# A change to a kernel

A Trainium2 kernel in raw Bass. Each change is traced through the code before it is run; then its result is given, and at the end why.

## The inputs

The reference program's inputs, by name, type and shape:

~~~text
x: float32 [2, 512, 128]
cond_1024: float32 [2, 128]
mask_BxS_bk0: bool [2, 512]
L0_cond_wi: float32 [128, 128]
L0_cond_ni: float32 [128]
L0_cond_wf: float32 [128, 128]
L0_cond_nf: float32 [128]
L0_cond_wg: float32 [128, 128]
L0_cond_ng: float32 [128]
L0_cond_wo: float32 [128, 128]
L0_cond_no_: float32 [128]
L0_cond_gn: float32 [128]
L0_cond_wm1: float32 [1024, 128]
L0_cond_nm1: float32 [128]
L0_cond_wm2: float32 [128, 512]
L0_cond_nm2: float32 [512]
L0_cond_wa0: float32 [128, 128]
L0_cond_na0: float32 [128]
L0_cond_wa1: float32 [1152, 128]
L0_cond_na1: float32 [128]
L0_cond_wa2: float32 [128, 576]
L0_cond_na2: float32 [576]
L0_cond_wa3: float32 [768, 128]
L0_cond_ba3: float32 [768]
L0_cond_na3: float32 [128]
L0_cond_wr: float32 [768]
L0_cond_wa4: float32 [768, 768]
L0_cond_ba4: float32 [768]
L0_cond_na4: float32 [768]
L1_cond_w_qkv: float32 [128, 384]
L1_cond_w_proj: float32 [128, 128]
L1_cond_b_proj: float32 [128]
L1_cond_w_fc1: float32 [128, 512]
L1_cond_b_fc1: float32 [512]
L1_cond_w_fc2: float32 [512, 128]
L1_cond_b_fc2: float32 [128]
L1_cond_w_ada: float32 [128, 768]
L1_cond_b_ada: float32 [768]
L2_cond_ada_w: float32 [128, 384]
L2_cond_ada_b: float32 [384]
L2_cond_ssm_w1: float32 [128, 128]
L2_cond_ssm_b1: float32 [128]
L2_cond_ssm_w2: float32 [128, 128]
L2_cond_ssm_b2: float32 [128]
L2_cond_bwd_w1: float32 [128, 128]
L2_cond_bwd_b1: float32 [128]
L2_cond_bwd_w2: float32 [128, 128]
L2_cond_bwd_b2: float32 [128]
L2_cond_ffada_w: float32 [128, 384]
L2_cond_ffada_b: float32 [384]
L2_cond_ff_w1: float32 [128, 256]
L2_cond_ff_b1: float32 [256]
L2_cond_ff_w2: float32 [256, 128]
L2_cond_ff_b2: float32 [128]
L3_cond_Wqkv: float32 [128, 384]
L3_cond_Wproj: float32 [128, 128]
L3_cond_bproj: float32 [128]
L3_cond_W1: float32 [128, 512]
L3_cond_b1: float32 [512]
L3_cond_W2: float32 [512, 128]
L3_cond_b2: float32 [128]
L3_cond_g1: float32 [128]
L3_cond_be1: float32 [128]
L3_cond_g2: float32 [128]
L3_cond_be2: float32 [128]
L3_cond_Wada: float32 [128, 768]
L3_cond_bada: float32 [768]
~~~

## The kernel

This version passes the check below. Parts that the changes do not touch are left out, as marked.

~~~python
import concourse.bass as bass
from concourse import mybir
from contextlib import ExitStack
F32, BF16, U8 = mybir.dt.float32, mybir.dt.bfloat16, mybir.dt.uint8
ACT = mybir.ActivationFunctionType
ALU = mybir.AluOpType
AX = mybir.AxisListType
B, S, D = 2, 512, 128
TB = S // 128
NH, HD = 16, D // 16
HG = 4
ADA = 576
ADC = 5
OUT6 = 6 * D
MAGIC = 12582912.0
SCALE = float(HD) ** -0.5
NEG = -1.0e30
PIECES = (0, 0, 0, 1, 1, 2)
PIECES_K = (0, 1, 2, 0, 1, 0)
KROWS = HD * len(PIECES)
MROW = 96
WA_N = (D, 2 * ADA, ADC * D, OUT6, 6 * OUT6)
WA_AT = (0, D, D + 2 * ADA, D + 2 * ADA + ADC * D, D + 2 * ADA + ADC * D + OUT6)
# ... lines 24 to 28 left out
ROWA = {"na0": 0, "na1": 128, "na2": 256, "na3": 832, "ba3": 960, "wr": 1728, "ba4": 2496, "na4": 3264}
ROWA_N = 4032
ATT_W = {"ada": 0, "qkv": 768, "proj": 1152, "fc1": 1280, "fc2": 1792}
ATT_WN = 2304
L2_W = {"ada": 0, "w1": 768, "w2": 1024, "f1": 1280, "f2": 1536}
L2_WN = 1792
COL = {"ada1": 0, "ada2": 4, "ada3": 8, "b1_1": 12, "b1_2a": 16, "b1_2f": 18, "b1_3": 20, "g1": 24, "be1": 25, "g2": 26, "be2": 27, "c": 28}
COL_N = 30
ROWG_N = 13 * D
def build(nc, x_in, out, wa_in, w0_in, w1_in, w2_in, w3_in, row0_in, rowa_in, rowg_in, col_in, mask_in, c_in, ident_in,
          cmask_in, inv_in, sel_in, fill_in):
    with ExitStack() as ctx:
        def sb(name, shape, dt=F32):
            return ctx.enter_context(nc.sbuf_tensor(name, shape, dt))
        sems = {}
        def sem(name):
            if name not in sems:
                sems[name] = ctx.enter_context(nc.semaphore(name))
            return sems[name]
# ... lines 48 to 51 left out
        QZ = big[:, 0:NH * B * S].rearrange("p (b h t) -> p h b t", h=NH, b=B)
        KZ = big[:, NH * B * S:].rearrange("p (b h t) -> p h b t", h=NH, b=B)
# ... lines 54 to 80 left out
        PS = [ctx.enter_context(nc.psum_tensor(f"ps{i}", [128, 512], F32)) for i in range(2)]
        E = [ctx.enter_context(nc.psum_tensor(f"pe{i}", [128, 2, 512], F32)) for i in range(2)]
        PS += [E[0][:, 0, :], E[0][:, 1, :], E[1][:, 0, :], E[1][:, 1, :]]
        PS += [ctx.enter_context(nc.psum_tensor(f"ps{i}", [128, 512], F32)) for i in range(6, 8)]
# ... lines 85 to 113 left out
        WG1_AT = (0, 128, 640, 896, 1152, 1280)
        WG0 = ((w1, ATT_W["proj"]), (w1, ATT_W["fc2"]), (w2, L2_W["w2"]), (w2, L2_W["f2"]), (w3, ATT_W["proj"]),
               (w3, ATT_W["fc2"]))
        def gated_w(n, b, c):
            w, at = WG0[n] if b == 0 else (wg1, WG1_AT[n])
            return w[:, at + c * D:at + (c + 1) * D]
        def gate_bias(n, b):
            return gbc[:, n // 2, b, n % 2]
        spl = tern[:, 0:6 * B * S].rearrange("p (k i b t) -> p k i b t", k=2, i=3, b=B)
        resid = tern[:, 6 * B * S:6 * B * S + 4 * S].bitcast(F32).rearrange("p (k t) -> p k t", k=2)
        V = [scr[:, 4096 + 2048 * b:6144 + 2048 * b].rearrange("p (t h e) -> p t h e", t=TB, h=NH) for b in range(B)]
        P = scr[:, 0:2 * HG * S].rearrange("p (i h t) -> p i h t", i=2, h=HG)
# ... lines 126 to 134 left out
        block = ctx.enter_context(nc.Block())
        def chained(eng, name):
            count = [0]
            def link(ins):
                count[0] += 1
                ins.then_inc(sem(name), 1)
                eng.wait_ge(sem(name), count[0])
            return link
        def tiles(b):
            return range(TB * b, TB * b + TB)
        def bt(b):
            return slice(TB * b, TB * b + TB)
        def wide(ap, n=TB):
            return ap.rearrange("p (o k) -> p o k", o=1).broadcast_to([128, n, ap.shape[1]])
        def per_token(ap, k=D):
            return ap.rearrange("p (t o) -> p t o", o=1).broadcast_to([128, ap.shape[1], k])
        def bank3(i):
            return bank[i].rearrange("p (t d) -> p t d", d=D)
        PARTS = ([(4, wa_f, WA_AT[4] + i * 1152, 1152, WA_AT[4] + i * 1152) for i in range(4)]
                 + [(5 + j, w0_f, W0_AT[j], W0_N[j], NWA + W0_AT[j]) for j in range(6)])
        LAYERS = {1: (w1, ATT_W), 2: (w2, L2_W), 3: (w3, ATT_W)}
        NORMS = [(1, 0, 1e-5), (1, 2, 1e-5), (2, 0, 1e-6), (2, 2, 1e-6), (3, 0, 1e-5), (3, 2, 1e-5)]
        MLPS = {1: dict(w=w1, at=ATT_W["fc1"], n=4, bias=COL["b1_1"], func=ACT.Gelu),
                2: dict(w=w2, at=L2_W["w1"], n=2, bias=COL["b1_2a"], func=ACT.Gelu),
                3: dict(w=w2, at=L2_W["f1"], n=2, bias=COL["b1_2f"], func=ACT.Gelu_apprx_tanh),
                5: dict(w=w3, at=ATT_W["fc1"], n=4, bias=COL["b1_3"], func=ACT.Gelu)}
        SEQ = ((0, "att", 1), (1, "mlp", 1), (2, "mlp", 2), (3, "mlp", 3), (4, "att", 3), (5, "mlp", 5))
        def max_steps(causal):
            steps = []
            for qt in range(TB):
                w = 128 * (qt + 1) if causal else S
                hb = max(1, 512 // w) if causal else 1
                hb = 2 if hb == 3 else min(hb, HG)
                for h in range(0, HG, hb):
                    steps.append((qt, list(range(h, min(h + hb, HG))), w))
            return steps
        START = {16: {0: ("v",), 1: ("q_high",), 3: ("k_high",), 4: ("low",)}, 11: {0: ("v", "q_high", "k_high", "low")}}
        OUTSIDE = ("v", "q_high", "k_high", "low", "norm")
        LAG = 2
        EARLY = {50: "o_turn", 53: "proj", 59: "n_turn"}
        COPIED, MODULATED = 52, 61
        TURNS = [(n, b) for n, _, _ in SEQ for b in range(B) if b or n not in (1, 5)]
        MLP_NO = {n: i for i, n in enumerate(MLPS)}
        TURN_BANK, QK_BANKS, V_BANKS = 4, (2, 3, 6, 2), (5, 3)
        RING = (0, 1, 7)
        def schedule(n):
            maxima = [("max", u, i) for u in range(8) for i in range(n)]
            at, slots = 0, [[]]
            def advance(to):
                nonlocal at
                while at < min(to, len(maxima)):
                    slots[-1] += [(item, 1) for item in START[n].get(at, ())]
                    slots[-1].append(maxima[at])
                    at += 1
                    if at > n and at % n == LAG:
                        slots[-1].append(("parts", at // n - 1))
            ahead = n + n // 2
            first = 2 * n
            advance(min(first, ahead))
            last = 8 * (len(maxima) - ahead + 0) // n
            for s in range(64):
                slots.append([])
                advance(min(ahead + ((s + 1) * n + 7) // 8 - (0 if s >= 39 else 0), first + (s + 1) * n // 5))
                if s == last + 1:
                    slots[-1].append(("parts", 7))
                if s >= 8 and s % 8 == 5:
                    slots[-1].append(("out", s // 8 - 1))
                if s in EARLY:
                    slots[-1].append((EARLY[s], 0))
            slots.append([("out", 7), ("o_turn", 1), ("proj", 1), ("norm", 1)])
            return slots
        def ring_place(n_max, item):
            ring_items = [x for slot in schedule(n_max) for x in slot if x[0] not in OUTSIDE]
            return ring_items.index(item)
        @block.sync
        def _(sp):
            def load(dst, src, name):
                sp.dma_start(dst, src).then_inc(sem(name), 16)
            load(crow[:], c_in, "ld_cond")
            load(rowa, rowa_in, "ld_cond")
            load(col[:], col_in, "ld_col")
            load(inv[:], inv_in, "ld_const")
            load(sel[:], sel_in, "ld_const")
            load(ident[:], ident_in, "ld_const")
            load(cmask[:], cmask_in, "ld_const")
            load(wa_f[:, 0:WA_AT[4]], wa_in[:, 0:WA_AT[4]], "ld_wa")
            load(x_tok[:], x_in.rearrange("b (t p) d -> p (b t) d", p=128), "ld_x")
            load(wa_f[:, WA_AT[4]:NWA], wa_in[:, WA_AT[4]:NWA], "ld_wa4")
            load(w0_f, w0_in, "ld_w0")
            load(row0[:], row0_in.broadcast_to([128, ROW0_N]), "ld_row0")
            load(w1[:], w1_in, "ld_w123")
            load(rowg[:], rowg_in.broadcast_to([128, ROWG_N]), "ld_w123")
            load(w2[:], w2_in, "ld_w123")
            load(w3[:], w3_in, "ld_w123")
            load(maskb[:], mask_in, "ld_w123")
            sp.wait_ge(sem("tern"), len(PARTS))
            sp.wait_ge(sem("params_rows"), 1)
            q_and_k = NH * B * S
            for at in (0, q_and_k):
                load(big[KROWS:MROW, at:at + q_and_k], fill_in[0:1, :].broadcast_to([MROW - KROWS, NH * B * S]), "filled")
            load(big[MROW:MROW + 3, q_and_k:], fill_in[1:2, :].broadcast_to([3, NH * B * S]), "filled")
            for a, (layer, causal) in enumerate(((1, False), (3, True))):
                def stack(b, i0, i1):
                    for i in range(i0, i1):
                        qk, j = i // len(PIECES), i % len(PIECES)
                        if j == 0:
                            sp.wait_ge(sem(f"a{a}_split"), 2 * b + qk + 1)
                        dst, piece = ((QZ, PIECES[j]), (KZ, PIECES_K[j]))[qk]
                        sp.dma_start(dst[HD * j:HD * j + HD, :, b, :],
                                     spl[:, qk, piece, b, :]).then_inc(sem(f"a{a}_stack{b}"), 16)
                n_dma = 2 * len(PIECES)
                stack(0, 0, n_dma)
                stack(1, 0, n_dma)
                for u in range(2 * TB):
                    b, g = u // 4, u % 4
                    sp.wait_ge(sem(f"a{a}_nmp"), u + 1)
                    sp.dma_start(QZ[MROW:MROW + 3, HG * g:HG * g + HG, b, :], nmp[:, u % 2]).then_inc(sem(f"a{a}_mrow{u % 2}"), 16)
            for b in range(B):
                sp.wait_ge(sem("x_done"), b + 1)
                sp.dma_start(out[b].rearrange("(t p) d -> p t d", p=128), x_tok[:, bt(b)]).then_inc(sem("stored"), 16)
            sp.wait_ge(sem("stored"), 16 * B)
        @block.gpsimd
        def _(pool):
            link = chained(pool, "pool_chain")
            def inv_root(dst, src, wait, count, done, n):
                pool.wait_ge(sem(wait), count)
                nc.gpsimd.tensor_tensor(dst, src, half[0:src.shape[0], 0:n], ALU.pow).then_inc(sem(done), 1)
            link(nc.gpsimd.memset(half[:], -0.5))
            nc.gpsimd.memset(ones[:], 1.0).then_inc(sem("ones"), 1)
            for k in range(6):
                if k in (2, 4):
                    b = k // 2 - 1
                    inv_root(rstd[:, bt(b)], var[:, bt(b)], "ln_a", b + 1, "ln_a_root", TB)
                inv_root(cst[:, 2:3], cst[:, 1:2], "c_ms", k + 1, "c_root", 1)
            def root(stage, b):
                inv_root(rstd[:, bt(b)], var[:, bt(b)], stage, b + 1, stage + "_root", TB)
            for b in range(B):
                root("ms_a", b)
            pool.wait_ge(sem("ld_w123"), 16 * 5)
            pool.wait_ge(sem("gates"), 3)
            for n, (w, at, k, layer, which) in enumerate((
                    (w1, ATT_W["proj"], 1, 0, 0), (w1, ATT_W["fc2"], 4, 0, 1), (w2, L2_W["w2"], 2, 1, 0),
                    (w2, L2_W["f2"], 2, 1, 1), (w3, ATT_W["proj"], 1, 2, 0), (w3, ATT_W["fc2"], 4, 2, 1))):
                if n == 2:
                    link(nc.gpsimd.tensor_tensor(rowg[:, 8 * D:9 * D], rowg[:, 8 * D:9 * D], rowg[:, 12 * D:13 * D], ALU.add))
                src = w[:, at:at + k * D].rearrange("p (c d) -> p c d", c=k)
                for b in (1, 0):
                    dst = wg1[:, WG1_AT[n]:WG1_AT[n] + k * D].rearrange("p (c d) -> p c d", c=k) if b else src
                    link(nc.gpsimd.tensor_tensor(dst, src, wide(gbc[:, layer, b, which], k), ALU.mult))
                    last = nc.gpsimd.tensor_tensor(gbc[:, layer, b, which], gbc[:, layer, b, which],
                                                   rowg[:, (6 + n) * D:(7 + n) * D], ALU.mult)
# ... lines 286 to 304 left out
            def add_bias(n, b):
                pool.wait_ge(sem("n_xn"), B * n + b + 1)
                if n == 2:
                    for t in tiles(b):
                        link(nc.gpsimd.tensor_scalar(junk[:, 0:D], gate_bias(n, b), maskf[:, t:t + 1], None, ALU.mult))
                        last = nc.gpsimd.tensor_tensor(x_tok[:, t], x_tok[:, t], junk[:, 0:D], ALU.add)
                        link(last)
                    pool.sem_inc(sem("n_bias"), 1)
                else:
                    nc.gpsimd.tensor_tensor(x_tok[:, bt(b)], x_tok[:, bt(b)], wide(gate_bias(n, b)),
                                            ALU.add).then_inc(sem("n_bias"), 1)
            def n_root(n, b):
                inv_root(rstd[:, bt(b)], var[:, bt(b)], "n_var", B * n + b + 1, "n_root", TB)
            for n, kind, layer in SEQ:
# ... lines 319 to 329 left out
                if kind == "att":
                    a = 0 if layer == 1 else 1
                    n_max = len(max_steps(layer == 3))
                    for u in range(8):
                        m = nm[:, u % 2]
# ... lines 335 to 353 left out
        def _(dve):
            v = nc.vector
            link = chained(dve, "dve_chain")
            def ternary(j, w, at, n, to):
                for lo in range(0, n, 1152):
                    m = min(1152, n - lo)
                    src, dst = w[:, at + lo:at + lo + m], tern[:, to + lo:to + lo + m]
                    v.tensor_scalar(dst, src, wsc[:, j:j + 1], 0.5, ALU.mult, ALU.is_gt)
                    link(v.tensor_scalar(below[:, 0:m], src, wsc[:, j:j + 1], -0.5, ALU.mult, ALU.is_lt))
                    link(v.tensor_tensor(dst, dst, below[:, 0:m], ALU.subtract))
            def weight_scales(k, j0, j1):
                dve.wait_ge(sem("wtotal"), k)
                s = slice(j0, j1)
                link(v.tensor_copy(mean[:, s], bank[7][:, s]))
                if k == 2:
                    link(v.tensor_tensor(mean[:, 4:5], mean[:, 4:5], bank[7][:, 11:12], ALU.add))
                link(v.tensor_tensor(mean[:, s], mean[:, s], inv[:, s], ALU.mult))
                link(v.tensor_scalar(mean[:, s], mean[:, s], 1e-5, None, ALU.max))
                v.tensor_scalar(m127[:, s], mean[:, s], 1.0 / 127.0, None, ALU.mult)
                link(v.reciprocal(wsc[:, s], mean[:, s]))
# ... lines 374 to 399 left out
            def norm_stats(b, eps, done):
                for t in tiles(b):
                    last = v.bn_stats(st6[:, t], x_tok[:, t])
                link(last)
                for t in tiles(b):
                    last = v.bn_aggr(mv[:, t], st6[:, t])
                link(last)
                v.tensor_scalar(var[:, bt(b)], mv[:, bt(b), 1], eps, None, ALU.add).then_inc(sem(done), 1)
            def normed(b, wait, count):
                dve.wait_ge(sem(wait), count)
                for t in tiles(b):
                    last = v.tensor_scalar(xn[:, t], x_tok[:, t], mv[:, t, 0:1], rstd[:, t:t + 1],
                                           ALU.subtract, ALU.mult)
                return last
            dve.wait_ge(sem("ld_cond"), 32)
            def row(name, n):
                return rowa[:, ROWA[name]:ROWA[name] + n]
            step = [0]
            def stats_rows(src, n, eps, fill, k):
                fill.pop(0)()
                dve.wait_ge(sem("c_ss"), k)
                v.tensor_scalar(cst[:, 1:2], cst[:, 0:1], 1.0 / n, eps, ALU.mult, ALU.add).then_inc(sem("c_ms"), 1)
                fill.pop(0)()
                dve.wait_ge(sem("c_root"), k)
# ... lines 424 to 446 left out
            def tern_wa(j, lo=0, n=None):
                return lambda: ternary(j, wa_f, WA_AT[j] + lo, n or WA_N[j], WA_AT[j] + lo)
            def nothing():
                pass
            def stats_x(b):
                def f():
                    if b == 0:
                        dve.wait_ge(sem("ld_x"), 16)
                    norm_stats(b, 1e-6, "ln_a")
                return f
            def normed_x(b):
                return lambda: link(normed(b, "ln_a_root", b + 1))
            def clip(i0, i1):
                def f():
                    for i in range(i0, i1):
                        _, w, at, n, _ = PARTS[i]
                        dve.wait_ge(sem("rounded"), i + 1)
                        v.tensor_scalar(w[:, at:at + n], w[:, at:at + n], MAGIC + 1.0, MAGIC - 1.0, ALU.min,
                                        ALU.max).then_inc(sem("clipped"), 1)
                return f
            def main_scales():
                dve.wait_ge(sem("ld_w0"), 16)
                weight_scales(2, 4, 11)
                dve.sem_inc(sem("wscales"), 1)
            bit_rows(cs[:, 0:D], D, "na0", 0, [tern_wa(1, 0, 576), tern_wa(1, 576, 576), nothing, nothing])
            link(v.tensor_scalar(cs[:, 0:D], bank[2][0:2, 0:D], cst[:, 6:7], None, ALU.mult))
            bit_rows(cs[:, 0:D], D, "na1", 1, [nothing, tern_wa(2), nothing, tern_wa(3)])
            for lo, hi, gbank in ((0, 512, 2), (512, ADA, 4)):
                last = v.tensor_scalar(cs[:, lo:hi], bank[gbank][0:2, 0:hi - lo], cst[:, 6:7], None, ALU.mult)
            link(last)
            dve.sem_inc(sem("c_gate"), 1)
            dve.wait_ge(sem("c_sig"), 1)
            for lo, hi, ybank in ((0, 512, 3), (512, ADA, 5)):
                last = v.scalar_tensor_tensor(cs[:, lo:hi], bank[ybank][0:2, 0:hi - lo], cst[:, 6:7], csg[:, lo:hi],
                                              ALU.mult, ALU.mult)
            link(last)
            bit_rows(cs[:, 0:ADA], ADA, "na2", 2, [stats_x(0), main_scales, normed_x(0), clip(0, 1)])
            link(v.tensor_scalar(cs[:, 0:D], bank[2][0:2, 0:D], cst[:, 6:7], None, ALU.mult))
            bit_rows(cs[:, 0:D], D, "na3", 3, [nothing, clip(1, 2), stats_x(1), clip(2, 3)])
            for lo, hi, ybank in ((0, 512, 2), (512, OUT6, 3)):
                last = v.scalar_tensor_tensor(cs[:, lo:hi], bank[ybank][0:2, 0:hi - lo], cst[:, 6:7],
                                              row("ba3", OUT6)[:, lo:hi], ALU.mult, ALU.add)
            link(last)
            dve.sem_inc(sem("c_src"), 1)
# ... lines 491 to 493 left out
            bit_rows(cs, OUT6, "na4", 4, [clip(4, 8), clip(8, 10), lambda: modulation(0),
                                          lambda: (modulation(1), modulation(2))])
            for lo, hi, ybank in ((0, 512, 2), (512, OUT6, 3)):
                last = v.scalar_tensor_tensor(cs[:, lo:hi], bank[ybank][0:2, 0:hi - lo], cst[:, 6:7],
                                              row("ba4", OUT6)[:, lo:hi], ALU.mult, ALU.add)
            link(last)
            v.tensor_scalar(cs[:, D:2 * D], cs[:, D:2 * D], 1.0, None, ALU.add)
# ... lines 501 to 503 left out
            def modulated(b, wait, at, done):
                if wait:
                    link(normed(b, wait, b + 1))
                    rows = pbc[:, b]
                else:
                    dve.wait_ge(sem("pbc"), b + 1)
                    rows = bank[4 * b + 2]
                link(v.tensor_tensor(mx[:, bt(b)], xn[:, bt(b)], wide(rows[:, at + D:at + 2 * D]), ALU.mult))
                v.tensor_tensor(mx[:, bt(b)], mx[:, bt(b)], wide(rows[:, at:at + D]), ALU.add).then_inc(sem(done), 1)
            def mean_square(b, wait, src, n, eps, done):
                dve.wait_ge(sem(wait), b + 1)
                v.tensor_scalar(var[:, bt(b)], src, 1.0 / n, eps, ALU.mult, ALU.add).then_inc(sem(done), 1)
# ... lines 516 to 529 left out
            def amax(b, m, src):
                return v.tensor_reduce(q4[:, 0, m, bt(b)], src, AX.X, ALU.max, apply_absolute_value=True)
            def ints(b, m, wait, count, bk, done):
                dve.wait_ge(sem(wait), count)
                v.tensor_scalar(qT[:, m, b], bank[bk], MAGIC, None, ALU.subtract).then_inc(sem(done), 1)
            def gated_add(b, m, wait, bk, at):
                if wait:
                    dve.wait_ge(sem(wait), b + 1)
                for i, t in enumerate(tiles(b)):
                    last = v.scalar_tensor_tensor(mx[:, t], bank[bk][:, i * D:(i + 1) * D], q4[:, 4, m, t:t + 1],
                                                  pbc[:, b, at:at + D], ALU.mult, ALU.mult)
                link(last)
                return v.tensor_tensor(x_tok[:, bt(b)], x_tok[:, bt(b)], mx[:, bt(b)], ALU.add)
            dve.wait_ge(sem("ld_row0"), 16)
            def a_product(b, m):
                name = ("ni", "nf", "ng")[m]
                link(v.tensor_tensor(vq[m][:, bt(b)], mx[:, bt(b)], wide(row0[:, ROW0[name]:ROW0[name] + D]), ALU.mult))
                link(amax(b, m, vq[m][:, bt(b)]))
            def a_factors(b):
                dve.wait_ge(sem("ms_a_root"), b + 1)
                factors(b, slice(0, 3), slice(WI, WI + 3), rstd[:, bt(b)], "fac_a")
            def a_ints(b, m):
                ints(b, m, "qm_aT", 3 * b + m + 1, 4 * b + (0, 2, 0)[m], "qT_a")
            def a_dequantised(b):
                dve.wait_ge(sem("y_a"), b + 1)
                for m, bk in enumerate((1, 3, 2)):
                    last = v.tensor_tensor(vq[m][:, bt(b)], bank3(4 * b + bk), per_token(q4[:, 4, m, bt(b)]), ALU.mult)
                last.then_inc(sem("yd_a"), 1)
            def scan_input(b):
                dve.wait_ge(sem("sig_a"), b + 1)
                link(v.tensor_tensor(vq[0][:, bt(b)], vq[0][:, bt(b)], sg[0][:, bt(b)], ALU.mult))
                v.tensor_tensor(vq[0][:, bt(b)], vq[0][:, bt(b)], sg[1][:, bt(b)], ALU.mult).then_inc(sem("iv"), 1)
            def scan(b):
                dve.wait_ge(sem("fT"), b + 1)
                v.tensor_tensor_scan(oT[:, b], hT[:, b], bank[4 * b], 0.0, ALU.mult, ALU.add).then_inc(sem("scan"), 1)
            def gated_scan(b):
                dve.wait_ge(sem("o_tok"), b + 1)
                dve.wait_ge(sem("gg"), b + 1)
                v.tensor_tensor(vq[0][:, bt(b)], bank3(4 * b + 3), vq[2][:, bt(b)], ALU.mult).then_inc(sem("u_a"), 1)
            def o_product(b):
                dve.wait_ge(sem("u_a"), b + 1)
                link(v.tensor_tensor(vq[1][:, bt(b)], vq[0][:, bt(b)], wide(row0[:, ROW0["no"]:ROW0["no"] + D]), ALU.mult))
                amax(b, 0, vq[1][:, bt(b)])
            def u_mean_square(b):
                s = bt(b)
                dve.wait_ge(sem("ms_o_root"), b + 1)
                link(v.tensor_copy(rr[:, 1, s], rstd[:, s]))
                dve.wait_ge(sem("ss_u"), b + 1)
                link(v.tensor_tensor(ssq[:, 2, s], ssq[:, 2, s], rr[:, 1, s], ALU.mult))
                link(v.tensor_tensor(ssq[:, 2, s], ssq[:, 2, s], rr[:, 1, s], ALU.mult))
                v.tensor_scalar(var[:, s], ssq[:, 2, s], 1.0 / D, 1e-8, ALU.mult, ALU.add).then_inc(sem("ms_u"), 1)
            def o_factors(b):
                s = bt(b)
                dve.wait_ge(sem("ms_u_root"), b + 1)
                link(v.tensor_tensor(rr[:, 1, s], rr[:, 1, s], rstd[:, s], ALU.mult))
                factors(b, 0, WO, rr[:, 1, s], "fac_o")
            def o_residual(b):
                link(gated_add(b, 0, "y_o", 4 * b + 1, 2 * D))
                norm_stats(b, 1e-6, "ln_b")
            def b_product(b):
                dve.wait_ge(sem("mx_b"), b + 1)
                link(v.tensor_tensor(xn[:, bt(b)], mx[:, bt(b)], wide(row0[:, ROW0["nm1"]:ROW0["nm1"] + D]), ALU.mult))
                link(amax(b, 0, xn[:, bt(b)]))
            def b_factors(b):
                dve.wait_ge(sem("ms_b_root"), b + 1)
                factors(b, 0, WM1, rstd[:, bt(b)], "fac_b")
            def hidden(t):
                dve.wait_ge(sem("h_sig"), t + 1)
                v.tensor_tensor(hu[:, t], bank[3 + 2 * (t % 2)], hv[:, t], ALU.mult).then_inc(sem("hu"), 1)
            def hidden_max(t):
                dve.wait_ge(sem("hv"), t + 1)
                ins = v.tensor_reduce(q4[:, 0, 1, t:t + 1], hv[:, t], AX.X, ALU.max, apply_absolute_value=True)
                if t % TB == TB - 1:
                    link(ins)
            def h_mean_square(b):
                s = bt(b)
                dq = q4[:, 4, 0, s]
                dve.wait_ge(sem("ss_h"), TB * (b + 1))
                link(v.tensor_tensor(ssq[:, 3, s], ssq[:, 3, s], dq, ALU.mult))
                link(v.tensor_tensor(ssq[:, 3, s], ssq[:, 3, s], dq, ALU.mult))
                v.tensor_scalar(var[:, s], ssq[:, 3, s], 1.0 / 512, 1e-8, ALU.mult, ALU.add).then_inc(sem("ms_h"), 1)
            def h_factors(b):
                s = bt(b)
                dve.wait_ge(sem("ms_h_root"), b + 1)
                link(v.tensor_tensor(rr[:, 2, s], q4[:, 4, 0, s], rstd[:, s], ALU.mult))
                factors(b, 1, WM2, rr[:, 2, s], "fac_h")
            def h_ints(t):
                dve.wait_ge(sem("hqT_ps"), t + 1)
                if t >= 2:
                    dve.wait_ge(sem("h_out"), t - 1)
                v.tensor_scalar(hqT[:, t % 2], bank[t % 2], MAGIC, None, ALU.subtract).then_inc(sem("hqT"), 1)
            def norm(n, b):
                norm_stats(b, NORMS[n][2], "n_var")
                n_normed(n, b)
            def h_residual(b):
                dve.wait_ge(sem("h_out"), TB * (b + 1))
                link(gated_add(b, 1, None, 6 + b, 5 * D))
                norm_stats(b, NORMS[0][2], "n_var")
            def n_normed(n, b):
                normed(b, "n_root", B * n + b + 1).then_inc(sem("n_xn"), 1)
            def less_high(a, b, qk):
                k = 2 * b + qk
                if b:
                    dve.wait_ge(sem(f"a{a}_split"), qk + 1)
                dve.wait_ge(sem(f"a{a}_hi"), k + 1)
                v.tensor_tensor(resid[:, qk], bank[QK_BANKS[k]], spl[:, qk, 0, b], ALU.subtract).then_inc(sem(f"a{a}_r"), 1)
            def low(a, b, qk):
                dve.wait_ge(sem(f"a{a}_mid"), 2 * b + qk + 1)
                v.tensor_tensor(spl[:, qk, 2, b], resid[:, qk], spl[:, qk, 1, b], ALU.subtract).then_inc(sem(f"a{a}_split"), 1)
            def split_qk(a, b):
                less_high(a, b, 0)
                less_high(a, b, 1)
                low(a, b, 0)
                low(a, b, 1)
            def values(a, b):
                dve.wait_ge(sem(f"a{a}_v"), b + 1)
                if a == 0 and b == 0:
                    dve.wait_ge(sem("v_ready"), 2)
                v.tensor_copy(V[b][:, :, :, 0:8].rearrange("p t h e -> p (t h) e"),
                              bank[V_BANKS[b]].rearrange("p (t e) -> p t e", e=8)).then_inc(sem(f"a{a}_vs"), 1)
# ... lines 650 to 789 left out
        def _(act):
# ... lines 791 to 796 left out
            def squares(count, n):
                act.wait_ge(sem("c_src"), count)
                s_.activation(junk[0:2, 0:n] if n <= 512 else jrow[:, 0:n], cs[:, 0:n], ACT.Square,
                              accum_out=cst[:, 0:1]).then_inc(sem("c_ss"), 1)
                act.wait_ge(sem("c_ss"), count)
            jrow = pbc[0:2, 0, :]
            def magnitudes(j, src, to, n):
                return s_.activation(tern[:, to:to + n], src[:, 0:n], ACT.Abs, accum_out=absum[:, j:j + 1])
            def rounded(i):
                j, w, at, n, _ = PARTS[i]
                src = w[:, at:at + n]
                s_.activation(src, src, ACT.Identity, bias=magic[:, 0:1], scale=wsc[:, j:j + 1]).then_inc(sem("rounded"), 1)
            def ternaries(i0, i1):
                for i in range(i0, i1):
                    _, w, at, n, to = PARTS[i]
                    act.wait_ge(sem("clipped"), i + 1)
                    s_.activation(tern[:, to:to + n], w[:, at:at + n], ACT.Identity,
                                  bias=magic[:, 1:2]).then_inc(sem("tern"), 1)
# ... lines 815 to 847 left out
            def table(func):
                s_.activation(warm[:], ones[:, 0:1], func)
            def row_squares(b, wait, src, k, done):
                act.wait_ge(sem(wait), b + 1)
                for i, t in enumerate(tiles(b)):
                    last = s_.activation(junk[:, i * D:(i + 1) * D], src(b, i, t), ACT.Square, accum_out=ssq[:, k, t:t + 1])
                last.then_inc(sem(done), 1)
                act.wait_ge(sem(done), b + 1)
            def quantise(b, wait, count, src, m, dst, done):
                act.wait_ge(sem(wait), count)
                for t in tiles(b):
                    last = s_.activation(dst[:, t], src[:, t], ACT.Identity, bias=magic[:, 0:1], scale=q4[:, 3, m, t:t + 1])
                last.then_inc(sem(done), 1)
            for b in range(B):
# ... lines 862 to 888 left out
            def gate(t):
                act.wait_ge(sem("h_ps"), t + 1)
                s_.activation(hv[:, t], bank[2 + 2 * (t % 2)], ACT.Silu, scale=q4[:, 4, 0, t:t + 1]).then_inc(sem("h_sig"), 1)
            def hidden_squares(t):
                act.wait_ge(sem("hu"), t + 1)
                if t >= 1:
                    act.wait_ge(sem("ss_h"), t)
                s_.activation(junk[:, 0:512], hu[:, t], ACT.Square, accum_out=ssq[:, 3, t:t + 1]).then_inc(sem("ss_h"), 1)
            def quantised_hidden(t):
                act.wait_ge(sem("fac_h"), t // TB + 1)
                s_.activation(hv[:, t], hv[:, t], ACT.Identity, bias=magic[:, 0:1],
                              scale=q4[:, 3, 1, t:t + 1]).then_inc(sem("qm_h"), 1)
# ... lines 901 to 909 left out
            def modulate(n, b, src, name, count):
                l, k, _ = NORMS[n]
                act.wait_ge(sem(name), count)
                if n == 0:
                    act.wait_ge(sem("gates"), 3)
                s_.activation(hT[:, b], src, ACT.Identity, bias=modc[:, l - 1, k, b:b + 1],
                              scale=modc[:, l - 1, k + 1, b:b + 1]).then_inc(sem("n_hT"), 1)
            for n, kind, layer in SEQ:
                if kind == "att":
                    a, causal = (0, False) if layer == 1 else (1, True)
                    for b in range(B):
                        modulate(n, b, bank[TURN_BANK], "n_T", TURNS.index((n, b)) + 1)
                        for qk in range(2):
                            i = 2 * b + qk
                            act.wait_ge(sem(f"a{a}_qk"), i + 1)
                            s_.copy(spl[:, qk, 0, b], bank[QK_BANKS[i]]).then_inc(sem(f"a{a}_hi"), 1)
                        for qk in range(2):
                            i = 2 * b + qk
                            act.wait_ge(sem(f"a{a}_r"), i + 1)
                            s_.copy(spl[:, qk, 1, b], resid[:, qk]).then_inc(sem(f"a{a}_mid"), 1)
                    def unit_out(u):
                        act.wait_ge(sem(f"a{a}_pv"), TB * (u + 1))
                        if u >= 2:
                            act.wait_ge(sem(f"a{a}_otok"), u - 1)
                        s_.copy(oT[:, u % 2], bank[6]).then_inc(sem(f"a{a}_pvs"), 1)
                    def turned_output(b):
                        r = ring_place(len(max_steps(causal)), ("o_turn", b))
                        act.wait_ge(sem(f"a{a}_ring"), r + 1)
                        s_.copy(hT[:, b], bank[RING[r % len(RING)]]).then_inc(sem(f"a{a}_oTs"), 1)
                    e = 0
                    table(ACT.Exp)
                    for u in range(8):
                        for kt in range(TB):
                            q0 = 128 * kt if causal else 0
                            for p in range(2):
                                if kt == 1 and p == 1 and u >= 1:
                                    unit_out(u - 1)
                                if e == COPIED:
                                    turned_output(0)
                                if e == MODULATED:
                                    r = ring_place(len(max_steps(causal)), ("n_turn", 0))
                                    modulate(n + 1, 0, bank[RING[r % len(RING)]], f"a{a}_ring", r + 1)
                                e += 1
                                act.wait_ge(sem(f"a{a}_sc"), e)
# ... lines 954 to 973 left out
        def _(pe):
# ... lines 975 to 1002 left out
            pe.wait_ge(sem("cT"), 1)
            for l, w in enumerate((w1, w2, w3)):
                for k, part in enumerate((0, 1, 3, 4)):
                    t_.matmul(bank[6][:, 8 * l + 2 * k:8 * l + 2 * k + 2], w[:, part * D:(part + 1) * D], cT[:],
                              start=True, stop=True)
                for b in range(B):
                    for k, part in enumerate((2, 5)):
                        last = t_.matmul(bank[(1, 4, 5)[l]][:, (2 * b + k) * D:(2 * b + k + 1) * D], cbc[:, b],
                                         w[:, part * D:(part + 1) * D], start=True, stop=True)
            last.then_inc(sem("mods"), 1)
            pe.wait_ge(sem("tern"), 4)
# ... lines 1014 to 1019 left out
            def turn(bk, src, b, done=None):
                for i, t in enumerate(tiles(b)):
                    last = t_.transpose(bank[bk][:, i * D:(i + 1) * D], src[:, t], ident[:])
                if done:
                    last.then_inc(sem(done), 1)
            def product(bk, m, b, j):
                at = NWA + W0_AT[j - 5]
                for i in range(TB):
                    last = t_.matmul(bank[bk][:, i * D:(i + 1) * D], qT[:, m, b, i * D:(i + 1) * D], tern[:, at:at + D],
                                     start=True, stop=True)
                return last
            pe.wait_ge(sem("tern"), len(PARTS))
            for b in range(B):
                pe.wait_ge(sem("pbc_copied"), b + 1)
# ... lines 1034 to 1057 left out
            def hidden_product(t):
                b, i = t // TB, t % TB
                at = NWA + W0_AT[WM1 - 5]
                pe.wait_ge(sem("qT_b"), b + 1)
                if t >= 2:
                    pe.wait_ge(sem("hu"), t - 1)
                for half_ in range(2):
                    last = t_.matmul(bank[2 + 2 * (t % 2) + half_], qT[:, 0, b, i * D:(i + 1) * D],
                                     tern[:, at + 512 * half_:at + 512 * (half_ + 1)], start=True, stop=True)
                last.then_inc(sem("h_ps"), 1)
            def turned_hidden(t):
                pe.wait_ge(sem("qm_h"), t + 1)
                if t >= 2:
                    pe.wait_ge(sem("hqT"), t - 1)
                for c in range(4):
                    last = t_.transpose(bank[t % 2][:, c * D:(c + 1) * D], hv[:, t, c * D:(c + 1) * D], ident[:])
                last.then_inc(sem("hqT_ps"), 1)
            def hidden_out(t):
                b, i = t // TB, t % TB
                at = NWA + W0_AT[WM2 - 5]
                pe.wait_ge(sem("hqT"), t + 1)
                for c in range(4):
                    last = t_.matmul(bank[6 + b][:, i * D:(i + 1) * D], hqT[:, t % 2, c * D:(c + 1) * D],
                                     tern[:, at + c * D:at + (c + 1) * D], start=(c == 0), stop=(c == 3))
                last.then_inc(sem("h_out"), 1)
# ... lines 1083 to 1092 left out
            def attention_turn(n, b):
                pe.wait_ge(sem("n_xn"), B * n + b + 1)
                turn(TURN_BANK, xn, b, "n_T")
            def attention_products(n, b):
                layer = SEQ[n][2]
                a = 0 if layer == 1 else 1
                w, at = LAYERS[layer][0], ATT_W["qkv"]
                pe.wait_ge(sem("n_hT"), B * n + b + 1)
                for qk in range(2):
                    if b == 1 and qk == 1:
                        pe.wait_ge(sem(f"a{a}_split"), 1)
                    t_.matmul(bank[QK_BANKS[2 * b + qk]], w[:, at + qk * D:at + (qk + 1) * D], hT[:, b],
                              start=True, stop=True).then_inc(sem(f"a{a}_qk"), 1)
            def attention_values(n, b):
                layer = SEQ[n][2]
                a = 0 if layer == 1 else 1
                w, at = LAYERS[layer][0], ATT_W["qkv"]
                if b == 1:
                    pe.wait_ge(sem(f"a{a}_split"), 2)
                for i in range(TB):
                    last = t_.matmul(bank[V_BANKS[b]][:, i * D:(i + 1) * D], hT[:, b, i * D:(i + 1) * D],
                                     w[:, at + 2 * D:at + 3 * D], start=True, stop=True)
                last.then_inc(sem(f"a{a}_v"), 1)
            for t in range(1, B * TB - 1):
                turned_hidden(t)
                hidden_out(t - 1)
            turned_hidden(B * TB - 1)
            attention_turn(0, 0)
            hidden_out(B * TB - 2)
            hidden_out(B * TB - 1)
            attention_products(0, 0)
            attention_values(0, 0)
            def mlp_in(n, b, c):
                m = MLPS[n]
                i = m["n"] * b + c
                if i >= 4:
                    pe.wait_ge(sem(f"n{n}_hid"), i - 3)
                t_.matmul(bank[2 + i % 4], m["w"][:, m["at"] + c * D:m["at"] + (c + 1) * D], hT[:, b],
                          start=True, stop=True).then_inc(sem(f"n{n}_h"), 1)
            for n, kind, layer in SEQ:
                if kind == "att":
                    a, causal = (0, False) if layer == 1 else (1, True)
                    if n != 0:
                        attention_turn(n, 0)
                        attention_products(n, 0)
                        attention_values(n, 0)
                    attention_turn(n, 1)
                    attention_products(n, 1)
                    steps = max_steps(causal)
                    ring = 0
                    slots = schedule(len(steps))
                    kinds = []
                    def consumed(r):
                        if kinds[r] == "n_turn":
                            pe.wait_ge(sem("n_hT"), B * (n + 1) + 1)
                            return
                        name = {"max": "max", "parts": "nmp", "out": "otok", "o_turn": "oTs", "proj": "x"}[kinds[r]]
                        pe.wait_ge(sem(f"a{a}_{name}"), kinds[:r + 1].count(kinds[r]))
                    def ring_item(item, u, i=0):
                        if item in OUTSIDE:
                            if item == "v":
                                attention_values(n, u)
                            return
                        b, g = u // 4, u % 4
                        r = len(kinds)
                        kinds.append(item)
                        if r >= len(RING):
                            consumed(r - len(RING))
                        dst = bank[RING[r % len(RING)]]
                        if item == "parts":
                            pe.wait_ge(sem(f"a{a}_nm3"), u + 1)
                            last = t_.transpose(dst.bitcast(BF16)[0:48, 0:128], nm3[:, u % 2].rearrange("p i k -> p (i k)"),
                                                cmask[:, 0])
                        elif item == "out":
                            pe.wait_ge(sem(f"a{a}_pvs"), u + 1)
                            for k in range(TB):
                                last = t_.transpose(dst[:, k * D:(k + 1) * D], oT[:, u % 2, k * D:(k + 1) * D], ident[:])
                        elif item in ("o_turn", "n_turn"):
                            if item == "o_turn":
                                pe.wait_ge(sem(f"a{a}_otok"), 4 * (u + 1))
                            else:
                                pe.wait_ge(sem("n_xn"), B * (n + 1) + u + 1)
                            for k, t in enumerate(tiles(u)):
                                last = t_.transpose(dst[:, k * D:(k + 1) * D], xn[:, t], ident[:])
                        elif item == "proj":
                            pe.wait_ge(sem(f"a{a}_oTs"), u + 1)
                            pe.wait_ge(sem("wg"), 6)
                            for k in range(TB):
                                last = t_.matmul(dst[:, k * D:(k + 1) * D], hT[:, u, k * D:(k + 1) * D],
                                                 gated_w(n, u, 0), start=True, stop=True)
                        else:
                            qt, hs, wd = steps[i]
                            if u == 4 and i == 0:
                                pe.wait_ge(sem(f"a{a}_split"), 4)
                                pe.wait_ge(sem(f"a{a}_stack1"), 16 * 2 * len(PIECES))
                            for k, h in enumerate(hs):
                                o = dst[:, k * wd:(k + 1) * wd]
                                last = t_.matmul(o, QZ[0:MROW, HG * g + h, b, qt * 128:(qt + 1) * 128],
                                                 KZ[0:MROW, HG * g + h, b, 0:wd], start=True, stop=not causal)
                                if causal:
                                    last = t_.matmul(o[:, wd - 128:wd], cmask[:, 0], cmask[:, 1], start=False, stop=True)
                        last.then_inc(sem(f"a{a}_ring"), 1)
                    def probs_out(u, kt):
                        b, g = u // 4, u % 4
                        q0 = 128 * kt if causal else 0
                        pe.wait_ge(sem(f"a{a}_p"), 2 * (TB * u + kt + 1))
                        if kt == 0 and u >= 1:
                            pe.wait_ge(sem(f"a{a}_pvs"), u)
                        for h in range(HG):
                            last = t_.matmul(bank[6][32 * h:32 * h + 32, q0:S], V[b][:, kt, HG * g + h, :],
                                             P[:, kt % 2, h, q0:S], start=(kt == 0), stop=(kt == TB - 1),
                                             tile_position=(0, 32 * h))
                        last.then_inc(sem(f"a{a}_pv"), 1)
                    pe.wait_ge(sem(f"a{a}_stack0"), 16 * 2 * len(PIECES))
                    pe.wait_ge(sem("filled"), 16 * 3)
                    pe.wait_ge(sem("n_var"), B * n + 2)
                    for x in slots[0]:
                        ring_item(*x)
                    pe.wait_ge(sem(f"a{a}_split"), 4)
                    pe.wait_ge(sem(f"a{a}_vs"), 2)
                    for s in range(64):
# ... lines 1214 to 1220 left out
                        for j in range(2):
                            h = HG * g + 2 * p + j
                            o = E[s % 2][:, j, q0:S]
                            last = t_.matmul(o, KZ[0:MROW + 3, h, b, kt * 128:(kt + 1) * 128],
                                             QZ[0:MROW + 3, h, b, q0:S], start=True, stop=not causal)
                            if causal:
                                last = t_.matmul(o[:, 0:128], cmask[:, 0], cmask[:, 2], start=False, stop=True)
# ... lines 1228 to 1256 left out
def kernel(**inputs):
# ... lines 1258 to 1262 left out
    def z(name):
        return g["L0_cond_" + name]
    def chunks(w, n):
        return w.reshape(n, 128, -1).transpose(1, 0, 2).reshape(128, -1)
# ... lines 1267 to 1270 left out
    def by_feature(w):
        qk = w[:, :2 * D].reshape(D, 2, NH, HD).transpose(0, 1, 3, 2).reshape(D, 2 * D)
        return np.concatenate([qk, w[:, 2 * D:]], 1)
    w1 = np.concatenate([g["L1_cond_w_ada"], by_feature(g["L1_cond_w_qkv"]), g["L1_cond_w_proj"], g["L1_cond_w_fc1"],
                         chunks(g["L1_cond_w_fc2"], 4)], 1)
# ... lines 1276 to 1291 left out
    i = np.arange(128)
    cmask = np.stack([np.eye(128), np.where(i[None] > i[:, None], NEG, 0.0), np.where(i[:, None] > i[None], NEG, 0.0)], 1)
    sel = np.zeros((2, B, 128), np.float32)
    for b in range(B):
        sel[b, b] = 1.0
    arrays = {
        "x": g["x"], "wa": wa, "w0": w0, "w1": w1, "w2": w2, "w3": w3, "row0": row0,
        "rowa": np.repeat(rowa, 2, 0), "rowg": rowg,
        "col": np.stack(cols, 1), "mask": g["mask_BxS_bk0"].reshape(B * TB, 128).T, "c": g["cond_1024"],
        "ident": np.eye(128, dtype=np.float32), "cmask": cmask.astype(ml_dtypes.bfloat16),
        "inv": np.tile(np.array([1.0 / k for k in numel], np.float32), (128, 1)), "sel": sel,
        "fill": np.stack([np.zeros(NH * B * S), np.ones(NH * B * S)]).astype(ml_dtypes.bfloat16),
    }
    arrays = {k: np.ascontiguousarray(v) for k, v in arrays.items()}
    nc = bacc.Bacc("TRN2", target_bir_lowering=False, num_devices=1)
    ap = {k: nc.dram_tensor("in_" + k, v.shape, mybir.dt.from_np(v.dtype), kind="ExternalInput").ap()
          for k, v in arrays.items()}
    out = nc.dram_tensor("out_x", (B, S, D), F32, kind="ExternalOutput").ap()
# ... lines 1310 to 1314 left out
~~~

## The check

Each version is built for the chip and then run in the instruction-level simulator with its race detector on. The run must end, and the outputs must be finite and agree with the reference within bounds. A version can fail by a data race, a semaphore race, a deadlock, NaN or inf, wrong values, a read of memory that it has not written, or a refusal by the build. The simulator fills memory that was never written with NaN and refuses most reads of bytes that still belong to an earlier tile.

## Change 1, to the kernel above

~~~diff
--- before.py
+++ after.py
@@ -168,11 +168,11 @@
                 for h in range(0, HG, hb):
                     steps.append((qt, list(range(h, min(h + hb, HG))), w))
             return steps
-        START = {16: {0: ("v",), 1: ("q_high",), 3: ("k_high",), 4: ("low",)}, 11: {0: ("v", "q_high", "k_high", "low")}}
+        START = {16: {2: ("v",), 3: ("q_high",), 5: ("k_high",), 6: ("low",)}, 11: {0: ("v", "q_high", "k_high", "low")}}
         OUTSIDE = ("v", "q_high", "k_high", "low", "norm")
         LAG = 2
-        EARLY = {50: "o_turn", 53: "proj", 59: "n_turn"}
-        COPIED, MODULATED = 52, 61
+        EARLY = {52: "o_turn", 54: "proj", 62: "n_turn"}
+        COPIED, MODULATED = 54, 64
         TURNS = [(n, b) for n, _, _ in SEQ for b in range(B) if b or n not in (1, 5)]
         MLP_NO = {n: i for i, n in enumerate(MLPS)}
         TURN_BANK, QK_BANKS, V_BANKS = 4, (2, 3, 6, 2), (5, 3)
~~~

### Trace

1. Hunks, in order, all inside one block of constants.
   - `START[16]` moves `v` from index 0 to 2, `q_high` 1 to 3, `k_high` 3 to 5, `low` 4 to 6. `START[11]` stays. This touches banks 3, 6 and 2, `spl`, `V[1]`, and `a0_split`, `a0_r`, `a0_vs`.
   - `EARLY` moves `o_turn` 50 to 52, `proj` 53 to 54, `n_turn` 59 to 62. This touches the ring banks 0, 1, 7 and `a*_ring`.
   - `COPIED` 52 to 54 and `MODULATED` 61 to 64 move the Act positions of `turned_output(0)` (`hT[:, 0]`, `oTs`) and `modulate(n + 1, 0, ...)` (`hT[:, 0]`, `n_hT`).

2. START. `max_steps(False)` gives 4 query tiles times 4 heads, 16 steps. `max_steps(True)` gives 1+2+4+4 = 11. So only layer 1 changes. The first `advance` reaches min(32, 24) = 24, so slot 0 is now max0, max1, v, max2, q_high, max3, max4, k_high, max5, low, max6, and so on.
   Can PE wedge? `attention_values(0, 1)` waits `a0_split` 2, which batch 0 supplies. max3 reuses max0's bank and waits `max` 1. No PE ring item in slot 0 waits for split 3 or 4. The one that does is `u == 4 and i == 0`, max index 64, and `pe.wait_ge(sem(f"a{a}_split"), 4)` follows slot 0. The DVE consumer body is left out, but the list is common to both. Nothing printed fails here.

3. Does bank 3 (`V_BANKS[1]`) meet the scores in E[0][:, 1]? The scores stand behind `a{a}_split` 4 and `a{a}_vs` 2, so the moved drains still precede them. Closed.

4. EARLY ring order, for 16 steps: `ahead` = 24, `first` = 32. At s=51 the target is 24 + (832+7)//8 = 128, so the maxima end there. `last` = 8*104//16 = 52, so parts 7 falls at s=53. For 11 steps: `ahead` = 16, and s=51 gives 16 + 579//8 = 88, the end; `last` = 52 as well.
   The tail is therefore the same in both: o_turn0 (s=52, place r), parts7 and out5 (s=53, r+1, r+2), proj0 (s=54, r+3), out6 (s=61, r+4), n_turn0 (s=62, r+5), then out7 (r+6), o_turn1 (r+7), proj1 (r+8).

5. Does proj0 wait for ever? It waits `oTs` 1, both through `consumed(r)` and by its own line. Act runs `turned_output(0)` at e == 54, after 54 waits on `sc`, the last for 54, which scores 0..53 supply. Those belong to slots up to 53, before proj0. parts7 and out5 reuse earlier places than o_turn0. `o_turn` itself needs `otok` 4, supplied by out 3 at s=37. The exact place of the score inside a slot is partly left out, but proj0 sits a slot later than score 53. `turned_output` takes its bank from `ring_place`, so the place follows the schedule. Nothing printed fails here.

6. MODULATED. On Act, `e = 0` precedes loops of 8 units × 4 kt × 2 p = 64 trips. The test `if e == MODULATED:` stands before `e += 1`. First trip tests 0, the second 1, a middle one 32, the last (u=7, kt=3, p=1) tests 63; then e becomes 64 and the loop is over. Does 64 ever match? Not at the printed test. With 61 it matched in unit 7, kt=2, p=1. So the printed `modulate(n + 1, 0, ...)` is never issued, in either attention.

7. Who else increments `n_hT` for (n+1, 0)? `modulate` ends in `.then_inc(sem("n_hT"), 1)`. For n=0 the two attention calls bring it to 2. The third was the dropped one. Lines 954 to 973 are left out; the passing version issues this call inside the loop, and a second unconditional call after it would count twice. `TURNS` excludes (1, 0) and (5, 0), in keeping with that one in-loop place.

8. Consequence on PE. proj1 at r+8 reuses the bank of r+5, which is n_turn0. `consumed` runs `pe.wait_ge(sem("n_hT"), B * (n + 1) + 1)`, that is 3. The value is 2. Could `modulate(1, 1)` raise it to 3? That needs `x_tok` of batch 1 after its projection, normalised and turned by PE, and proj1 is precisely what PE is holding back. PE stops there, and the DVE residual of batch 1 and all of the MLP wait behind it. This is a cycle that no schedule breaks.

9. Weighing. START and the EARLY/COPIED shifts show no fault in the printed lines. The certain fault is `MODULATED = 64` in a loop whose tested values end at 63: `n_hT` stays at 2 and PE waits for 3 in the first attention, long before any output is stored. The only escape would be an unseen test of the same constant after the loop. The forecast is a deadlock.

Verdict before the run: it deadlocks (chance of passing: 6 in 100).

### Result

The version deadlocked.

~~~text
DeadlockException: Deadlock detected!
simulate(): machine quiescent with 31 timeline(s) still parked — deadlock:
  core 0 I-119: parked on SemWait { wait: SyncWait { sync_type: semaphore, id: 118, ant_name: Some("a1_split"), wait_mode: sem_ge_imm, wait_value: Some(1), wait_reg: None }, receive_overhead_ns: 0 }
  core 0 I-1519: parked on SemWait { wait: SyncWait { sync_type: semaphore, id: 212, ant_name: Some("a0_ring"), wait_mode: sem_ge_imm, wait_value: Some(147), wait_reg: None }, receive_overhead_ns: 7 }
  core 0 I-2458: parked on SemWait { wait: SyncWait { sync_type: semaphore, id: 212, ant_name: Some("a0_ring"), wait_mode: sem_ge_imm, wait_value: Some(148), wait_reg: None }, receive_overhead_ns: 8 }
[cut]
~~~

## Trying a fix

Steps 6 and 7 found it: `MODULATED = 64` never matches. Counted places make `a0_ring` 147 out7 and 148 o_turn1, so PE stops before step 8's proj1, likely at a left-out `n_hT` wait. Index 63 is the last reachable trip. The message is cut.

~~~diff
--- before.py
+++ after.py
@@ -173,5 +173,5 @@
         LAG = 2
         EARLY = {52: "o_turn", 54: "proj", 62: "n_turn"}
-        COPIED, MODULATED = 54, 64
+        COPIED, MODULATED = 54, 63
         TURNS = [(n, b) for n, _, _ in SEQ for b in range(B) if b or n not in (1, 5)]
         MLP_NO = {n: i for i, n in enumerate(MLPS)}
~~~

At index 63 the printed test matches once per attention, so `n_hT` reaches 3 in the first. Act's wait for `n_turn`, place 146, rests on slot 62, before score 63; no circle shows. Proj0's read of `hT[:, 0]` precedes that transpose in PE order, so the overwrite is guarded. The second attention keeps the same tail order. The remaining risk is left-out code after the loop, or a fault in the second attention that the deadlock hid; both look small. Chance of passing: 88 in 100.

The patched version passed the check.

The run confirms that the call at index 63 ends the deadlock, which was seen in the first attention, and that both attentions then run to the end; no chip run was made. The patch cures the fault and gives up one index of the change, 64 to 63. The START, EARLY and `COPIED` moves passed together; none was run alone. Where PE stopped remains a guess at left-out lines. In the forecast, 146 is the count; the place is 145. Moving n_turn to 61 would restore the two-slot gap, untested.

## Why change 1 failed

The rule comes from the code: a semaphore wait can end only if the instructions actually issued supply its count. `if e == MODULATED:` decides at build time whether `modulate(n + 1, 0, ...)` is emitted. Before the change the value 61 lay inside the loop's range, with n_turn at 59 ahead of it.

A chip would hang too: the instruction is absent from the program, and the Trainium skill on debugging hangs lists unsatisfiable semaphore waits as a cause.

The trace in hindsight. Step 6 decided it. Step 7 counts `n_hT` rightly; the absence of another call rested on left-out lines, and the patched version's pass supports it.

Step 8 is false in "PE stops there": the unmet count 147 belongs to out7, place 146, two items before proj1. Out7 reuses place 143, proj0, so `consumed` there waits for `x` and not `n_hT`; the stop likely lies in a left-out wait.

The findings of no fault for START in step 2 and for proj0 in step 5 hold: the patched version keeps those moves and ran both attentions to the end.

To carry over. When a constant picks the trip of a loop at which an instruction is issued, check that the tested counter can reach it; here the test precedes the increment, so 63 is the last value, and a missed match leaves short every wait that needs the semaphore increment of the instruction left out.
